# Setup phase rescheduled: sine tables, transposed coefficients, row scales and first group statistics reassigned across engines

A Trainium2 kernel in raw Bass, reviewed for correctness before it was run.

## The reference

~~~python
import numpy as np
import jax
import jax.numpy as jnp
def _softmax(x, axis=-1):
    return jax.nn.softmax(x, axis=axis)
def _gelu(x):
    return jax.nn.gelu(x, approximate=True)
def _silu(x):
    return jax.nn.silu(x)
def _sigmoid(x):
    return jax.nn.sigmoid(x)
def _layernorm(x, axis=-1, eps=1e-5):
    m = jnp.mean(x, axis=axis, keepdims=True)
    v = jnp.var(x, axis=axis, keepdims=True)
    return (x - m) / jnp.sqrt(v + eps)
def _scatter_add(tgt, idx, src, axis=0):
    return tgt.at[idx].add(src)
def _segment_sum(src, seg, n):
    return jax.ops.segment_sum(src, seg, n)
kernel_name = 'mk_conv_preact_d1_conv_nchw128_13a5b9'
def setup_inputs(seed: int = 0):
    np.random.seed(seed)
    _w = jnp.asarray
    def _rec_inputs():
        import jax
        import jax.numpy as jnp
        _gk = jax.random.key(seed)
        x = -0.0003929 + 0.9999 * jax.random.normal(jax.random.fold_in(_gk, 1), (2, 128, 256, 256), jnp.float32)
        return x
    x = _rec_inputs()
    def _L0_conv_setup():
        import jax, jax.numpy as jnp
        import numpy as np
        H, N, LMAX, KCH = (128, 64, 256, 2)
        def _ssm_kernel(A_re, A_im, C_re, C_im, log_dt, L):
            A = A_re + 1j * A_im
            C = C_re + 1j * C_im
            dt = jnp.exp(log_dt)
            dtA = dt[:, None] * A
            K = C * (jnp.exp(dtA) - 1.0) / A
            vand = jnp.exp(dtA[:, :, None] * jnp.arange(L, dtype=dtA.real.dtype))
            return 2.0 * jnp.einsum('chn,hnl->chl', K, vand).real
        def _bidir_pad(k, L_in):
            k0, k1 = (k[:1], k[1:])
            fwd = jnp.pad(k0, ((0, 0), (0, 0), (0, L_in)))
            bwd = jnp.pad(k1[..., ::-1], ((0, 0), (0, 0), (L_in, 0)))
            return fwd + bwd
        key = jax.random.key(seed)
        ks = jax.random.split(key, 8)
        B, L1, L2 = (2, 256, 256)
        u = jax.random.normal(ks[0], (B, H, L1, L2), jnp.float32)
        D = jax.random.normal(ks[1], (1, H), jnp.float32)
        def kparams(k_c, k_ci, k_dt):
            A_re = -0.5 * jnp.ones((H, N), jnp.float32)
            A_im = jnp.pi * jnp.broadcast_to(jnp.arange(N, dtype=jnp.float32), (H, N))
            C_re = jax.random.normal(k_c, (KCH, H, N), jnp.float32) * 0.5 ** 0.5
            C_im = jax.random.normal(k_ci, (KCH, H, N), jnp.float32) * 0.5 ** 0.5
            log_dt = jax.random.uniform(k_dt, (H,), jnp.float32, minval=np.log(0.001), maxval=np.log(0.1))
            return (A_re, A_im, C_re, C_im, log_dt)
        A_re0, A_im0, C_re0, C_im0, log_dt0 = kparams(ks[2], ks[3], ks[4])
        A_re1, A_im1, C_re1, C_im1, log_dt1 = kparams(ks[5], ks[6], ks[7])
        return {'u': u, 'D': D, 'A_re0': A_re0, 'A_im0': A_im0, 'C_re0': C_re0, 'C_im0': C_im0, 'log_dt0': log_dt0, 'A_re1': A_re1, 'A_im1': A_im1, 'C_re1': C_re1, 'C_im1': C_im1, 'log_dt1': log_dt1}
    _L0_conv_all = _L0_conv_setup()
    _L0_conv_in = {k: v for k, v in _L0_conv_all.items() if k in ('D', 'A_re0', 'A_im0', 'C_re0', 'C_im0', 'log_dt0', 'A_re1', 'A_im1', 'C_re1', 'C_im1', 'log_dt1', )}
    del _L0_conv_all
    return {
        "x": x,
        "L0_conv_D": _L0_conv_in["D"],
        "L0_conv_A_re0": _L0_conv_in["A_re0"],
        "L0_conv_A_im0": _L0_conv_in["A_im0"],
        "L0_conv_C_re0": _L0_conv_in["C_re0"],
        "L0_conv_C_im0": _L0_conv_in["C_im0"],
        "L0_conv_log_dt0": _L0_conv_in["log_dt0"],
        "L0_conv_A_re1": _L0_conv_in["A_re1"],
        "L0_conv_A_im1": _L0_conv_in["A_im1"],
        "L0_conv_C_re1": _L0_conv_in["C_re1"],
        "L0_conv_C_im1": _L0_conv_in["C_im1"],
        "L0_conv_log_dt1": _L0_conv_in["log_dt1"],
    }
def reference(x, L0_conv_D, L0_conv_A_re0, L0_conv_A_im0, L0_conv_C_re0, L0_conv_C_im0, L0_conv_log_dt0, L0_conv_A_re1, L0_conv_A_im1, L0_conv_C_re1, L0_conv_C_im1, L0_conv_log_dt1):
    import jax
    import jax.numpy as jnp
    def _L0_conv_ref(u, D, A_re0, A_im0, C_re0, C_im0, log_dt0, A_re1, A_im1, C_re1, C_im1, log_dt1):
        import jax, jax.numpy as jnp
        import numpy as np
        H, N, LMAX, KCH = (128, 64, 256, 2)
        def _ssm_kernel(A_re, A_im, C_re, C_im, log_dt, L):
            A = A_re + 1j * A_im
            C = C_re + 1j * C_im
            dt = jnp.exp(log_dt)
            dtA = dt[:, None] * A
            K = C * (jnp.exp(dtA) - 1.0) / A
            vand = jnp.exp(dtA[:, :, None] * jnp.arange(L, dtype=dtA.real.dtype))
            return 2.0 * jnp.einsum('chn,hnl->chl', K, vand).real
        def _bidir_pad(k, L_in):
            k0, k1 = (k[:1], k[1:])
            fwd = jnp.pad(k0, ((0, 0), (0, 0), (0, L_in)))
            bwd = jnp.pad(k1[..., ::-1], ((0, 0), (0, 0), (L_in, 0)))
            return fwd + bwd
        B, _, L1, L2 = u.shape
        Lk1, Lk2 = (min(L1, LMAX), min(L2, LMAX))
        k1 = _bidir_pad(_ssm_kernel(A_re0, A_im0, C_re0, C_im0, log_dt0, Lk1), L1)
        k2 = _bidir_pad(_ssm_kernel(A_re1, A_im1, C_re1, C_im1, log_dt1, Lk2), L2)
        P1, P2 = (L1 + Lk1, L2 + Lk2)
        u_f = jnp.fft.rfftn(u, s=(P1, P2), axes=(-2, -1))
        kf1 = jnp.fft.fft(k1, n=P1, axis=-1)
        kf2 = jnp.fft.rfft(k2, n=P2, axis=-1)
        k_f = jnp.einsum('chm,chn->chmn', kf1, kf2)
        y_f = jnp.einsum('bhmn,chmn->bchmn', u_f, k_f)
        y = jnp.fft.irfftn(y_f, s=(P1, P2), axes=(-2, -1))[..., :L1, :L2]
        y = y + jnp.einsum('bhxy,ch->bchxy', u, D)
        return y.reshape(B, -1, L1, L2)
    def _gn(v, G=32, eps=1e-5):
        B_, C_, H_, W_ = v.shape
        g = v.reshape(B_, G, C_ // G, H_, W_)
        m = jnp.mean(g, axis=(2, 3, 4), keepdims=True)
        s = jnp.var(g, axis=(2, 3, 4), keepdims=True)
        return ((g - m) / jnp.sqrt(s + eps)).reshape(v.shape)
    def _ln_c(v, eps=1e-6):
        m = jnp.mean(v, axis=1, keepdims=True)
        s = jnp.var(v, axis=1, keepdims=True)
        return (v - m) / jnp.sqrt(s + eps)
    def _ln_t(v, eps=1e-5):
        m = jnp.mean(v, axis=-1, keepdims=True)
        s = jnp.var(v, axis=-1, keepdims=True)
        return (v - m) / jnp.sqrt(s + eps)
    def _to_tokens(v):
        B_, C_, H_, W_ = v.shape
        return v.reshape(B_, C_, H_ * W_).transpose(0, 2, 1)
    def _from_tokens(t, like):
        B_, C_, H_, W_ = like.shape
        return t.transpose(0, 2, 1).reshape(B_, C_, H_, W_)
    x = x + _L0_conv_ref(_gn(x), L0_conv_D, L0_conv_A_re0, L0_conv_A_im0, L0_conv_C_re0, L0_conv_C_im0, L0_conv_log_dt0, L0_conv_A_re1, L0_conv_A_im1, L0_conv_C_re1, L0_conv_C_im1, L0_conv_log_dt1)
    return x
_drawn_inputs = setup_inputs
def setup_inputs(seed=0):
    import zlib
    import numpy as np
    out = dict(_drawn_inputs(seed))
    spreads = {'L0_conv_A_re0': (-0.5, 0.2), 'L0_conv_A_re1': (-0.5, 0.2)}
    factors = {}
    for name, (base, spread) in spreads.items():
        noise = np.random.default_rng([zlib.crc32(name.encode()), seed]).standard_normal(out[name].shape)
        drawn = base * np.exp(spread * noise) if base else spread * noise
        out[name] = jnp.asarray(drawn.astype(out[name].dtype))
    for name, factor in factors.items():
        out[name] = (out[name] * factor).astype(out[name].dtype)
    return out
~~~

## The kernel before

This version passed the check below.

Parts that the change does not touch are left out, as marked.

~~~python
import math
from contextlib import ExitStack
import concourse.bass as bass
from concourse import mybir
ALU = mybir.AluOpType
ACT = mybir.ActivationFunctionType
AX = mybir.AxisListType
F32 = mybir.dt.float32
F16 = mybir.dt.float16
I32 = mybir.dt.int32
P = 128
B, C, L = 2, 128, 256
N = 64
GC = 4
G = C // GC
UNITS = G * B
PAIRS = UNITS * 2
LOW, HIGH = 32, 8
U_SCALE = 64.0
T_SCALE = float(2 ** 15)
Z_SCALE = 2.0 ** -15
Y_SCALE = 1.0 / (U_SCALE * T_SCALE * Z_SCALE * T_SCALE)
GN_EPS = 1e-5
TINY = 1e-30
MAGIC = 1.5 * 2 ** 23
TWO_PI = 2.0 * math.pi
# ... lines 27 to 31 left out
SPLIT_LEAD = 3
VAR_LEAD = 4
MEAN_LEAD = 8
STAT_LEAD = 12
BODY = 16
W_COLS = L + 2
def conv_block(nc, x, D, A_re, A_im, C_re, C_im, log_dt, out):
    x_v = x.rearrange("b (g c) (p s) w -> b g p c (s w)", c=GC, s=2)
    out_v = out.rearrange("b (g c) (p s) w -> b g p c (s w)", c=GC, s=2)
    v_dram = nc.dram_tensor("v_rows", [C, 4, 2 * L], F16, kind="Internal")
    y_dram = nc.dram_tensor("y_factor", [2, C // 2], F32, kind="Internal")
    ctx = ExitStack()
    with ctx:
        def sb(name, shape, dt=F32, where=ctx):
            return where.enter_context(nc.sbuf_tensor(name, shape, dt))
        def pb(name, shape, where=ctx):
            return where.enter_context(nc.psum_tensor(name, shape, F32))
        def sem(name):
            return ctx.enter_context(nc.semaphore(name))
        x_lo = sb("x_lo", [P, 4, GC, 2 * L])
        W = sb("W", [P, 2, GC * 4, W_COLS], F16)
# ... lines 53 to 141 left out
        s_turned = sem("turned_in_sbuf")
        s_kturn = sem("k_turned_in_psum")
        s_kturned = sem("k_turned_in_sbuf")
        s_mod = sem("moduli_ready")
        s_turns = sem("scalar_turns_ready")
        s_pturns = sem("pool_turns_ready")
        s_whole = sem("whole_turns_ready")
        s_frac = sem("fractions_ready")
        s_sine = sem("sines_ready")
        s_tab = [sem(f"tables_ready_axis{a}") for a in range(2)]
        s_ptab = sem("pool_tables_ready")
        s_fpool = sem("pool_fractions_ready")
        s_swap = sem("exchanged_in_psum")
        s_ga = sem("g_a_ready")
        s_g = sem("g_ready")
        s_mode = sem("mode_sums_in_psum")
        s_gb = sem("mode_sums_in_sbuf")
        s_rows = sem("rows_in_psum")
        s_g32 = sem("rows_in_sbuf")
        s_g32b = sem("backward_rows_in_sbuf")
        s_hi = sem("v_hi_ready")
        s_l1 = sem("absolute_sums_ready")
        s_l1v = sem("vector_absolute_sums_ready")
        s_v16 = sem("v_rows_ready")
        s_vout = [sem(f"v_rows_stored{e}") for e in range(2)]
        s_yout = sem("y_factor_stored")
        s_wfirst = sem("first_toeplitz_half_loaded")
        s_mean1 = sem("group1_means_in_psum")
        s_ybc = sem("y_factor_broadcast")
        x_loaded = [sem(f"x_loaded{i}") for i in range(8)]
        w_loaded = [sem(f"w_loaded{i}") for i in range(2)]
        stored = [sem(f"stored{i}") for i in range(4)]
        bn_done = sem("bn_done")
# ... lines 175 to 195 left out
        TURNS = PAIRS // BODY
# ... lines 197 to 218 left out
        def _(sp):
            with nc.allow_non_contiguous_dma(reason="two numbers per channel"):
                for a in range(2):
                    sp.dma_start(ldt[:, a:a + 1], log_dt[a].rearrange("(h o) -> h o", o=1)).then_inc(s_ldt, 16)
            for a in range(2):
                sp.dma_start(a_in[:, 0, a, :], A_re[a]).then_inc(s_a, 16)
                sp.dma_start(a_in[:, 1, a, :], A_im[a]).then_inc(s_a, 16)
            for a in range(2):
                sp.dma_start(c_in[:, 0, :, a, :], C_re[a].rearrange("c h n -> h c n")).then_inc(s_c, 16)
                sp.dma_start(c_in[:, 1, :, a, :], C_im[a].rearrange("c h n -> h c n")).then_inc(s_c, 16)
            def load_x(v, g):
                sp.dma_start(x_tile(v), x_v[v % 2, g]).then_inc(x_loaded[v], 16)
            def w_rows(g, first, last):
                return bass.AP(v_dram, g * (GC * 4 * 2 * L) + first * (2 * L), [[2, P], [2 * L, last - first], [1, W_COLS]])
            def load_w(slot, g):
                sp.dma_start(W[:, slot, :, :], w_rows(g, 0, GC * 4)).then_inc(w_loaded[slot], 16)
            load_x(0, 0)
            sp.dma_start(d_bc[:, :], D.partition_broadcast(P)).then_inc(s_dbc, 16)
            for v in range(1, 4):
                load_x(v, v // 2)
            sp.wait_ge(s_mode, 1)
            load_x(4, 2)
            load_x(5, 2)
            v_rows = v_dram.ap().rearrange("(e h) r m -> e h (r m)", e=2)
            for e in range(2):
                sp.wait_ge(s_v16, 2 * e + 3)
                sp.dma_start(v_rows[e], v16[:, 2 * e:2 * e + 2, :, :].rearrange("h a l m -> h (a l m)")
                             ).then_inc(s_vout[e], 16)
                if e == 0:
                    with nc.allow_non_contiguous_dma(reason="one number per channel"):
                        sp.dma_start(y_dram.ap().rearrange("e h -> h e"), yf[:, :]).then_inc(s_yout, 16)
            sp.wait_ge(s_vout[0], 16)
            sp.dma_start(W[:, 0, 0:8, :], w_rows(0, 0, 8)).then_inc(s_wfirst, 16)
            sp.dma_start(W[:, 0, 8:16, :], w_rows(0, 8, 16)).then_inc(w_loaded[0], 16)
            sp.wait_ge(s_yout, 16)
            sp.dma_start(y_bc[:, :], y_dram.ap().rearrange("e h -> (e h)").partition_broadcast(P)
                         ).then_inc(s_ybc, 16)
            load_x(6, 3)
            load_w(1, 1)
            load_x(7, 3)
            sp.wait_ge(s_vout[1], 16)
            def store(it, v):
                sp.wait_ge(y_free, it * (2 * BODY) + 4 * v + 6)
                sp.dma_start(out_v[v % 2, it * 4 + v // 2], t_sb[:, v % 4, :, :]).then_inc(stored[v % 4], 16)
            def unit(it, v, first, last):
                if not last:
                    sp.wait_ge(u_done, it * BODY + 2 * v + 2)
                    sp.wait_ge(t_done, it * BODY + 2 * v + 2)
                    load_x(v, it * 4 + 4 + v // 2)
                if v or not first:
                    store(it, v - 1)
                if v % 2 == 0 and not (first and v == 0) and not (last and v == 6):
                    sp.wait_ge(s2_done, it * (2 * BODY) + 4 * v)
                    load_w((v // 2 + 1) % 2, it * 4 + v // 2 + 1)
            for v in range(8):
                unit(0, v, True, False)
            with sp.Fori(1, TURNS - 1) as it:
                for v in range(8):
                    unit(it, v, False, False)
# ... lines 278 to 280 left out
            for v in range(4):
                sp.wait_ge(stored[v], 32 * TURNS)
        @block.gpsimd
        def _(pool):
# ... lines 285 to 294 left out
            def after(*instructions):
                for ins in instructions:
                    ins.then_inc(s_k, 1)
                count[0] += len(instructions)
                pool.wait_ge(s_k, count[0])
            def tt(out, a, b, op):
                return pool.tensor_tensor(out, a, b, op)
            k = [kw[:, i, :] for i in range(12)]
# ... lines 303 to 308 left out
            pool.wait_ge(s_a, 64)
            after(tt(k[0], a_re, a_re, ALU.mult), tt(k[1], a_im, a_im, ALU.mult))
            after(tt(k[2], k[0], k[1], ALU.add))
            pool.tensor_scalar(k[2], k[2], 0.5, 0.0, ALU.mult, ALU.add).then_inc(s_den, 1)
            pool.wait_ge(s_c, 64)
            after(tt(kc[:, 0], c_re, both(a_re), ALU.mult), tt(kc[:, 1], c_im, both(a_im), ALU.mult),
                  tt(kc[:, 2], c_re, both(a_im), ALU.mult), tt(kc[:, 3], c_im, both(a_re), ALU.mult))
            after(tt(kc[:, 4], kc[:, 0], kc[:, 1], ALU.add), tt(kc[:, 5], kc[:, 2], kc[:, 3], ALU.subtract))
            pool.wait_ge(s_turned, 1)
            pool.wait_ge(s_phase, 2)
            pool.nop(nofuse=True)
            for c in (2, 4):
                for i in range(8):
                    pool.tensor_scalar(tab[:, 8 * c + i, :], turned[:, 0:2, :].rearrange("p a h -> p (a h)"),
                                       float(8 * (c - 1) + i), phase[:, 0:1], ALU.mult, ALU.add).then_inc(s_pturns, 1)
            pool.wait_ge(s_rden, 1)
            after(tt(kc[:, 4], kc[:, 4], both(k[2]), ALU.mult),
                  tt(kc[:, 5], kc[:, 5], both(k[2]), ALU.mult))
            for c in (1, 2):
                pool.wait_ge(s_whole, c)
                part = tab[:, 8 * c:8 * c + 8, :]
                tt(part, part, whole[:, c % 2], ALU.subtract).then_inc(s_fpool, 1)
            pool.wait_ge(s_sin, 1)
            after(tt(k[3], sinh[:, :], sinh[:, :], ALU.mult))
            after(pool.tensor_scalar(k[3], k[3], -2.0, 0.0, ALU.mult, ALU.add))
            pool.wait_ge(s_em, 2)
            after(tt(k[4], ep[:, :], k[3], ALU.mult), tt(k[5], ep[:, :], sin1[:, :], ALU.mult))
            after(tt(k[4], k[4], em[:, :], ALU.add))
            after(tt(kc[:, 0], kc[:, 4], both(k[4]), ALU.mult), tt(kc[:, 1], kc[:, 5], both(k[5]), ALU.mult),
                  tt(kc[:, 2], kc[:, 5], both(k[4]), ALU.mult), tt(kc[:, 3], kc[:, 4], both(k[5]), ALU.mult))
            part = [kc[:, i].rearrange("p c (a n) -> p (c a) n", a=2) for i in range(4)]
            after(tt(srcs[:, 6:10, 0, :], part[0], part[1], ALU.add), tt(srcs[:, 10:14, 0, :], part[2], part[3], ALU.subtract))
            pool.tensor_scalar(srcs[:, 6:10, 1, :], srcs[:, 6:10, 0, :], -1.0, 0.0, ALU.mult, ALU.add).then_inc(s_ksrc, 1)
            pool.tensor_copy(srcs[:, 10:14, 1, :], srcs[:, 10:14, 0, :]).then_inc(s_ksrc, 1)
            pool.wait_ge(s_frac, 3)
            pool.wait_ge(s_kturned, 2)
            for a in range(2):
                cols = slice(a * P, a * P + P)
                pool.wait_ge(s_tab[a], 1)
                for c in range(2):
                    k_a = turned[:, 6 + 2 * c + a, :]
                    tt(g_a[:, c, :, cols], tab[:, 0:HIGH, cols],
                       k_a.unsqueeze(1).to_broadcast([P, HIGH, P]), ALU.mult).then_inc(s_ga, 1)
                if a == 0:
                    for c in (3, 4):
                        pool.wait_ge(s_sine, c + 1)
                        tt(tab[:, 8 * c:8 * c + 8, P:2 * P], tab[:, 8 * c:8 * c + 8, P:2 * P],
                           mod_lo[:, 8 * c - 8:8 * c, P:2 * P], ALU.mult).then_inc(s_ptab, 1)
            pool.wait_ge(s_dbc, 16)
            def newton(it, j):
                if j % 4 == 0 and exists(it, j + VAR_LEAD):
                    gg = (j + VAR_LEAD) // 4
                    q, n = gg % 2, it * 4 + gg
                    m, r = negm[:, q, :], nw[:, q, 6:8]
                    d = d_grp[:, q, :].unsqueeze(1).to_broadcast([P, 2, GC])
# ... lines 364 to 370 left out
                    pool.wait_ge(nw_done, n * 6 + 2)
                    pool.nop(nofuse=True)
                    pool.tensor_scalar(nw[:, q, 4:6], nw[:, q, 2:4], -0.5, 1.5, ALU.mult, ALU.add).then_inc(nw_done, 1)
                    pool.wait_ge(nw_done, n * 6 + 3)
                    pool.tensor_tensor(r, nw[:, q, 4:6], r0[:, q, :], ALU.mult).then_inc(nw_done, 1)
# ... lines 376 to 386 left out
                    pool.tensor_scalar(u_coef[:, gg % 4, :, :], nw[:, q, 6:10].rearrange("p (c u) -> p c u", c=2),
                                       U_SCALE, None, ALU.mult).then_inc(coef_done, 1)
            def split(it, j):
                if exists(it, j + SPLIT_LEAD):
                    jj = j + SPLIT_LEAD
# ... lines 392 to 399 left out
                    for c in (2 * (jj % 2), 2 * (jj % 2) + 1):
                        ins = pool.tensor_scalar(t_sb[:, v % 4, c, :], x_tile(v)[:, c, :],
                                                 t_coef[:, k, 0, b, c:c + 1], t_coef[:, k, 1, b, c:c + 1],
                                                 ALU.mult, ALU.add)
                    ins.then_inc(t_done, 1)
            def y_factors(it, j):
                if j % 4 == 3 and exists(it, j + 1):
# ... lines 407 to 409 left out
            def step(it, j):
# ... lines 411 to 413 left out
                y_factors(it, j)
            newton(0, -VAR_LEAD)
            for j in (-3, -2, -1):
                split(0, j)
            pool.wait_ge(s_ybc, 16)
            run_steps(pool, step)
        @block.scalar
        def _(act):
# ... lines 422 to 424 left out
            def copy_turned(rows):
                for r, e in rows:
                    act.activation(turned[:, r:e, :], p_turn[:, r // 4, 128 * (r % 4):128 * (r % 4) + 128 * (e - r)]
                                   .rearrange("p (r h) -> p r h", h=P), ACT.Copy).then_inc(s_turned, 1)
            act.wait_ge(s_turn, 1)
            copy_turned(((0, 4), (4, 6)))
            act.wait_ge(s_turned, 2)
            x_t = turned[:, 4:6, :].rearrange("p a h -> p (a h)")
            for b in range(HIGH):
                act.activation(mod_hi[:, b, :], x_t, ACT.Exp, scale=float(LOW * b)).then_inc(s_mod, 1)
            act.wait_ge(s_phase, 2)
            for b in range(16, 24):
                act.activation(tab[:, HIGH + b, :], turned[:, 0:2, :].rearrange("p a h -> p (a h)"),
                               ACT.Identity, scale=float(b), bias=phase[:, 0:1]).then_inc(s_turns, 1)
            for b in range(LOW):
                act.activation(mod_lo[:, b, :], x_t, ACT.Exp, scale=float(b)).then_inc(s_mod, 1)
            for c in range(5):
                if c in (1, 2):
                    act.wait_ge(s_fpool, c)
                else:
                    act.wait_ge(s_frac, max(c - 1, 1))
                part = tab[:, 8 * c:8 * c + 8, :]
                act.activation(part, part, ACT.Sin, scale=TWO_PI).then_inc(s_sine, 1)
                if c == 3:
                    act.wait_ge(s_kturn, 1)
                    for i in range(2):
                        act.activation(turned[:, 6 + 4 * i:10 + 4 * i, :].rearrange("p r h -> p (r h)"),
                                       p_kturn[:, 512 * i:512 * i + 512], ACT.Copy).then_inc(s_kturned, 1)
            def root(it, j):
                if j % 4 == 0 and exists(it, j + VAR_LEAD):
                    gg = (j + VAR_LEAD) // 4
                    q, n = gg % 2, it * 4 + gg
                    ps = 8 * ((gg + 1) % 2)
                    act.wait_ge(stat_ps, n + 2)
                    act.activation(ve[:, q, :], st_ps[:, ps + 4:ps + 6], ACT.Identity, bias=eps_gn[:, 0:1]
                                   ).then_inc(ve_done, 1)
                    act.wait_ge(ve_done, n + 1)
                    act.activation(sd[:, q, :], ve[:, q, :], ACT.Sqrt).then_inc(sd_done, 1)
            def deviation(it, j):
                if j % 4 == 0 and exists(it, j + MEAN_LEAD):
                    gg = (j + MEAN_LEAD) // 4
                    q, n = gg % 2, it * 4 + gg
                    means = st_ps[:, 8 * q:8 * q + 4].rearrange("p (u s) -> p u s", s=2)[:, :, 0]
                    act.wait_ge(stat_ps, n + 1)
                    act.activation(negm[:, q, :], means, ACT.Copy, scale=-1.0).then_inc(negm_done, 1)
                    act.wait_ge(negm_done, n + 1)
                    for u in range(2):
# ... lines 472 to 474 left out
                    for u in range(2):
                        act.activation(st[:, 1 - q, 4 + u:5 + u], sq[:, q, u:u + 1], ACT.Identity,
                                       bias=st[:, q, 2 * u + 1:2 * u + 2]).then_inc(dev_done, 1)
            def split(it, j):
                if exists(it, j + SPLIT_LEAD):
                    jj = j + SPLIT_LEAD
# ... lines 481 to 490 left out
                    act.wait_ge(s1_done, least(m - 3))
                    act.activation(xh[:, jj % 4], u_sb[:, jj % 4], ACT.Copy).then_inc(xh_done, 1)
            def z_hi(it, j):
                if exists(it, j + 1):
# ... lines 495 to 498 left out
                    act.activation(zh[:, z], z_ps[:, z].rearrange("p i (a r t) -> p (i a) t r", a=2, t=2)
                                   [:, :, ::-1, ::-1], ACT.Copy, scale=Z_SCALE).then_inc(zh_done, 1)
            def step(it, j):
                root(it, j)
                if not (isinstance(it, int) and BODY * it + j < 0):
                    split(it, j)
                z_hi(it, j)
                deviation(it, j)
            deviation(0, -MEAN_LEAD)
            act.wait_ge(s_mode, 1)
            act.activation(gb, p_mode[:, :, :], ACT.Copy).then_inc(s_gb, 1)
            root(0, -VAR_LEAD)
            act.wait_ge(s_mean1, 1)
            deviation(0, -VAR_LEAD)
            act.wait_ge(s_rows, 2)
            for dst, src in row_parts(1):
                act.activation(dst, src, ACT.Copy).then_inc(s_g32b, 1)
            act.wait_ge(s_g32, 2)
            act.wait_ge(s_g32b, 2)
            for r in range(2):
                if r:
                    act.wait_ge(s_l1, r)
                act.activation(gabs, g32[:, r, :], ACT.Abs, accum_out=l1[:, r:r + 1]).then_inc(s_l1, 1)
            act.wait_ge(s_v16, 1)
            for r in range(4):
                act.activation(v16[:, r, 0, :], g32[:, r, :], ACT.Copy, scale=rl1[:, r:r + 1]).then_inc(s_hi, 1)
            for j in (-3, -2, -1):
                split(0, j)
            run_steps(act, step)
        @block.tensor
        def _(pe):
            def partition_sums(it, j):
                if j % 4 == 0 and exists(it, j + VAR_LEAD) or j == -MEAN_LEAD:
                    gg = (j + MEAN_LEAD) // 4
                    q, n = gg % 2, it * 4 + gg
                    if exists(it, j + MEAN_LEAD):
                        pe.wait_ge(agg_done, n * 2 + 2)
                    if exists(it, j + VAR_LEAD):
                        pe.wait_ge(dev_done, n * 4)
                    pe.matmul(st_ps[:, 8 * q:8 * q + 6], ones[:, :], st[:, q, :], start=True, stop=True
                              ).then_inc(stat_ps, 1)
            def first_product(it, j):
                if exists(it, j + 1):
                    jj = j + 1
                    w = jj // 4 % 2
                    if isinstance(it, int) and it == 0 and jj == 0:
                        pe.wait_ge(s_wfirst, 16)
                    elif isinstance(it, int) and it == 0 and jj == 1:
                        pe.wait_ge(w_loaded[0], 16)
                    elif jj % 4 == 0:
                        pe.wait_ge(w_loaded[w], it * 32 + 16 * (jj // 8) + 16)
                    pe.wait_ge(xl_done, it * BODY + j + 2)
                    for i in range(2):
                        row = 4 * (2 * (jj % 2) + i)
                        for t in range(2):
                            n_mm = 0
                            for s in range(2):
                                for u, half in ((xh, 0), (xh, 1), (xl, 0)):
                                    ins = pe.matmul(z_ps[:, jj % 2, i, L * t:L * t + L], u[:, jj % 4, 2 * i + s, t, :],
                                                    W[:, w, row + half, s:s + L], start=n_mm == 0, stop=n_mm == 5)
                                    n_mm += 1
                    ins.then_inc(s1_done, 1)
            def second_product(it, j):
                if exists(it, j):
                    w = j // 4 % 2
                    pe.wait_ge(zl_done, it * BODY + j + 1)
                    for i in range(2):
                        row = 4 * (2 * (j % 2) + i) + 2
                        pe.wait_ge(y_free, it * (2 * BODY) + 2 * j + i + 1)
                        for s in range(2):
                            n_mm = 0
                            for t in range(2):
                                for z, half in ((zh, 0), (zh, 1), (zl, 0)):
                                    ins = pe.matmul(y_ps[:, i, L * s:L * s + L], z[:, j % 2, 2 * i + t, s, :],
                                                    W[:, w, row + half, t:t + L], start=n_mm == 0, stop=n_mm == 5)
                                    n_mm += 1
                        ins.then_inc(s2_done, 1)
            pe.wait_ge(s_const, 6)
            pe.wait_ge(s_srcs, 4)
            for r in range(6):
                ins = pe.transpose(p_turn[:, r // 4, 128 * (r % 4):128 * (r % 4) + 128],
                                   srcs[:, r].rearrange("p a n -> p (a n)"), ident[:, :])
            ins.then_inc(s_turn, 1)
            pe.wait_ge(s_ksrc, 2)
            for r in range(8):
                ins = pe.transpose(p_kturn[:, 128 * r:128 * r + 128],
                                   srcs[:, 6 + r].rearrange("p a n -> p (a n)"), ident[:, :])
            ins.then_inc(s_kturn, 1)
            pe.wait_ge(s_turned, 2)
            for a in range(2):
                pe.wait_ge(s_tab[a], 1)
                for i in range(2):
                    ins = pe.matmul(p_turn[:, 2 * a + i, :].rearrange("p (b h) -> p b h", h=P), swap[:, :],
                                    tab[:, 4 * i:4 * i + 4, a * P:a * P + P], start=True, stop=True)
                ins.then_inc(s_swap, 1)
            pe.wait_ge(s_kturned, 2)
            for a in range(2):
                pe.wait_ge(s_tab[a], 5 if a == 0 else 3)
                if a == 1:
                    pe.wait_ge(s_ptab, 2)
                pe.wait_ge(s_g, a + 1)
                for h in range(C):
                    q, hs = 32 * (2 * a + h // (C // 2)), h % (C // 2)
                    ins = pe.matmul(p_mode[q:q + 32, hs, :], tab[:, HIGH:, a * P + h],
                                    g_b[:, :, :, a * P + h], start=True, stop=True)
            ins.then_inc(s_mode, 1)
            pe.wait_ge(s_st, 1)
            partition_sums(0, -MEAN_LEAD)
            pe.wait_ge(dev_done, 4)
            pe.matmul(st_ps[:, 12:14], ones[:, :], st[:, 1, 4:6], start=True, stop=True).then_inc(stat_ps, 1)
            pe.wait_ge(s_gb, 1)
            for c in range(2):
                for a in range(HIGH):
                    ins = pe.transpose(p_rows[:, c, a, :], gb[:, :, c, a], ident[:, :])
                ins.then_inc(s_rows, 1)
            pe.wait_ge(agg_done, 4)
            pe.wait_ge(ve_done, 1)
            pe.matmul(st_ps[:, 8:12], ones[:, :], st[:, 1, 0:4], start=True, stop=True).then_inc(s_mean1, 1)
            pe.wait_ge(s_g32b, 2)
            pe.wait_ge(s_g32, 2)
            def step(it, j):
                partition_sums(it, j)
                first_product(it, j)
                second_product(it, j)
            run_steps(pe, step)
        @block.vector
        def _(dve):
            count = [0]
            def chain(ins):
                count[0] += 1
                ins.then_inc(s_v, 1)
                dve.wait_ge(s_v, count[0])
            def exp_parts(src, res, power, w):
                k, r = w
                chain(dve.tensor_scalar(r, src, -87.0, 88.0, ALU.max, ALU.min))
                chain(dve.tensor_scalar(k, r, 1.0 / math.log(2.0), MAGIC, ALU.mult, ALU.add))
                chain(dve.tensor_scalar(k, k, MAGIC, None, ALU.subtract))
# ... lines 636 to 639 left out
                for f in (720.0, 120.0, 24.0, 6.0, 2.0, 1.0):
                    chain(dve.scalar_tensor_tensor(res, res, 1.0 / f, r, ALU.add, ALU.mult))
            def sums(it, j):
                if exists(it, j + STAT_LEAD):
                    jj = j + STAT_LEAD
# ... lines 645 to 654 left out
            def root_reciprocal(it, j):
                if j % 4 == 0 and exists(it, j + VAR_LEAD):
                    gg = (j + VAR_LEAD) // 4
                    dve.wait_ge(sd_done, it * 4 + gg + 1)
                    dve.reciprocal(r0[:, gg % 2, :], sd[:, gg % 2, :]).then_inc(rec_done, 1)
            w0, w1, w2 = (wk[:, i, :] for i in range(3))
            dve.memset(phase[0:N, :], 0.25).then_inc(s_phase, 1)
            dve.memset(phase[N:P, :], 0.0).then_inc(s_phase, 1)
            dve.memset(st[:, 0, 4:6], 0.0).then_inc(s_st, 1)
            dve.wait_ge(s_ldt, 32)
            exp_parts(ldt[:, :], dt[:, :], dt_pow[:, :], (wk[:, 0, 0:2], wk[:, 1, 0:2]))
            chain(dve.scalar_tensor_tensor(dt[:, :], dt[:, :], 1.0, dt_pow[:, :], ALU.add, ALU.mult))
            dve.wait_ge(s_a, 64)
            for a in range(2):
                dve.tensor_scalar(xz[:, a * N:a * N + N], a_in[:, 0, a, :], dt[:, a:a + 1], None, ALU.mult)
                dve.tensor_scalar(th[:, 0, a * N:a * N + N], a_in[:, 1, a, :], dt[:, a:a + 1], None, ALU.mult)
                chain(dve.tensor_scalar(th[:, 1, a * N:a * N + N], a_in[:, 1, a, :], dt[:, a:a + 1], float(LOW),
                                        ALU.mult, ALU.mult))
            chain(dve.tensor_scalar(turns[:, :, :], th[:, :, :], 1.0 / TWO_PI, MAGIC, ALU.mult, ALU.add))
            chain(dve.tensor_scalar(turns[:, :, :], turns[:, :, :], MAGIC, None, ALU.subtract))
            chain(dve.scalar_tensor_tensor(tau[:, :, :], turns[:, :, :], -TP1, th[:, :, :], ALU.mult, ALU.add))
            chain(dve.scalar_tensor_tensor(tau[:, :, :], turns[:, :, :], -TP2, tau[:, :, :], ALU.mult, ALU.add))
            chain(dve.scalar_tensor_tensor(tau[:, :, :], turns[:, :, :], -TP3, tau[:, :, :], ALU.mult, ALU.add))
            chain(dve.tensor_scalar(tau[:, :, :], tau[:, :, :], 1.0 / TWO_PI, -0.5, ALU.mult, ALU.max))
            dve.tensor_scalar(tau[:, :, :], tau[:, :, :], 0.5, None, ALU.min).then_inc(s_tau, 1)
            dve.wait_ge(s_tau, 1)
            for h in range(2):
                dve.tensor_copy(srcs[:, 0:4, h, :], tau[:, :, :].rearrange("p l (a n) -> p (l a) n", a=2)
                                ).then_inc(s_srcs, 1)
                dve.tensor_copy(srcs[:, 4:6, h, :], xz[:, :].rearrange("p (a n) -> p a n", a=2)
                                ).then_inc(s_srcs, 1)
            dve.wait_ge(s_den, 1)
            dve.reciprocal(kw[:, 2, :], kw[:, 2, :]).then_inc(s_rden, 1)
            for j in (-12, -11):
                sums(0, j)
            dve.wait_ge(s_turned, 1)
            dve.wait_ge(s_phase, 2)
            for c in range(5):
                part = tab[:, 8 * c:8 * c + 8, :]
                if c < 2:
                    src = turned[:, (2 if c == 0 else 0):(4 if c == 0 else 2), :].rearrange("p a h -> p (a h)")
                    for b in range(8):
                        ins = dve.tensor_scalar(tab[:, 8 * c + b, :], src, float(b),
                                                phase[:, 0:1], ALU.mult, ALU.add)
                    chain(ins)
                elif c == 3:
                    dve.wait_ge(s_turns, 8)
                else:
                    dve.wait_ge(s_pturns, 4 * c)
                if c > 2:
                    dve.wait_ge(s_fpool, c - 2)
                ins = dve.tensor_scalar(whole[:, c % 2], part, MAGIC, MAGIC, ALU.add, ALU.subtract)
                if c in (1, 2):
                    ins.then_inc(s_whole, 1)
                else:
                    chain(ins)
                    dve.tensor_tensor(part, part, whole[:, c % 2], ALU.subtract).then_inc(s_frac, 1)
                if c == 2:
                    exp_parts(xz[:, :], em[:, :], w2, (w0, w1))
                    chain(dve.tensor_tensor(em[:, :], em[:, :], w2, ALU.mult))
                    dve.tensor_tensor(ep[:, :], em[:, :], w2, ALU.add).then_inc(s_em, 1)
                    dve.nop(nofuse=True)
                    dve.scalar_tensor_tensor(em[:, :], w2, -1.0, em[:, :], ALU.add, ALU.add
                                             ).then_inc(s_em, 1)
            e_x = p_turn[:, :, :].rearrange("p (a i) (b h) -> p a (i b) h", a=2, h=P)
            dve.wait_ge(s_mod, 40)
            for a in range(2):
                cols = slice(a * P, a * P + P)
                for c in range(5 if a == 0 else 3):
                    dve.wait_ge(s_sine, c + 1)
                    part = tab[:, 8 * c:8 * c + 8, cols]
                    m = mod_hi[:, :, cols] if c == 0 else mod_lo[:, 8 * c - 8:8 * c, cols]
                    dve.tensor_tensor(part, part, m, ALU.mult).then_inc(s_tab[a], 1)
                if a == 0:
                    dve.wait_ge(s_tab[0], 5)
                else:
                    dve.wait_ge(s_ptab, 2)
                dve.wait_ge(s_swap, a + 1)
                dve.wait_ge(s_kturned, 2)
                for c in range(2):
                    k_b = turned[:, 10 + 2 * c + a, :]
                    ins = dve.tensor_tensor(g_b[:, c, :, cols], e_x[:, a, :, :],
                                            k_b.unsqueeze(1).to_broadcast([P, HIGH, P]), ALU.mult)
                chain(ins)
                dve.wait_ge(s_ga, 2 * a + 2)
                dve.tensor_tensor(g_b[:, :, :, cols], g_b[:, :, :, cols], g_a[:, :, :, cols], ALU.add
                                  ).then_inc(s_g, 1)
            for j in range(-10, -4):
                sums(0, j)
            dve.wait_ge(s_rows, 1)
            for dst, src in row_parts(0):
                dve.tensor_copy(dst, src).then_inc(s_g32, 1)
            root_reciprocal(0, -VAR_LEAD)
            dve.wait_ge(s_g32, 2)
            dve.wait_ge(s_g32b, 2)
            for r in (2, 3):
                dve.tensor_reduce(l1[:, r:r + 1], g32[:, r, :], AX.X, ALU.add, apply_absolute_value=True
                                  ).then_inc(s_l1v, 1)
            dve.wait_ge(s_l1, 2)
            dve.wait_ge(s_l1v, 2)
            chain(dve.tensor_scalar(l1[:, :], l1[:, :], TINY, None, ALU.max))
            chain(dve.reciprocal(rl1[:, :], l1[:, :]))
            chain(dve.tensor_scalar(rl1[:, :], rl1[:, :], T_SCALE, None, ALU.mult))
            l1_v = l1[:, :].rearrange("p (e x) -> p x e", e=2)
            dve.scalar_tensor_tensor(yf[:, :], l1_v[:, 0, :], Y_SCALE, l1_v[:, 1, :], ALU.mult, ALU.mult
                                     ).then_inc(s_v16, 1)
            for r in range(4):
                dve.wait_ge(s_hi, r + 1)
                dve.scalar_tensor_tensor(v16[:, r, 1, :], g32[:, r, :], rl1[:, r:r + 1], v16[:, r, 0, :],
                                         ALU.mult, ALU.subtract).then_inc(s_v16, 1)
            dve.engine_nop().then_inc(y_free, 2)
            for j in (-4, -3, -2):
                sums(0, j)
            def z_lo(it, j):
                if exists(it, j + 1):
                    k = (j + 1) % 2
                    dve.wait_ge(zh_done, it * BODY + j + 2)
                    z_v = z_ps[:, k].rearrange("p i (a r t) -> p (i a) t r", a=2, t=2)
                    for s in range(2):
                        ins = dve.scalar_tensor_tensor(zl[:, k, :, s, :], z_v[:, :, 1 - s, ::-1], Z_SCALE,
                                                       zh[:, k, :, s, :], ALU.mult, ALU.subtract)
                    ins.then_inc(zl_done, 1)
            def results(it, j):
                if exists(it, j):
# ... lines 779 to 781 left out
                    for i in range(2):
# ... lines 783 to 786 left out
                        dve.scalar_tensor_tensor(t_v, y_v, y_grp[:, k, c:c + 1], t_v,
                                                 ALU.mult, ALU.add).then_inc(y_free, 1)
            def step(it, j):
                sums(it, j)
                root_reciprocal(it, j)
                z_lo(it, j)
# ... lines 793 to 795 left out
_INS = ["x", "L0_conv_D", "L0_conv_A_re0", "L0_conv_A_re1", "L0_conv_A_im0", "L0_conv_A_im1",
        "L0_conv_C_re0", "L0_conv_C_re1", "L0_conv_C_im0", "L0_conv_C_im1",
        "L0_conv_log_dt0", "L0_conv_log_dt1"]
def kernel(**inputs):
# ... lines 800 to 804 left out
    for name in _INS:
        a = np.ascontiguousarray(inputs[name])
        arrays[f"in_{name}"] = a
        args.append(nc.dram_tensor(f"in_{name}", a.shape, mybir.dt.from_np(a.dtype), kind="ExternalInput").ap())
    out = nc.dram_tensor("out", (B, C, L, L), F32, kind="ExternalOutput").ap()
# ... lines 810 to 814 left out
~~~

## The change

The change shortens the setup before the main loop. VectorE computes the exponential factors early, takes the fractional parts of four of the five table chunks and copies the transposed coefficients out of PSUM. ScalarE evaluates the sines in the order 0, 2, 3, 1, 4, so that GpSimd can do chunk 1 late. The row scales are computed per channel half, so the first half of `v16` can be finished and stored sooner. The first group's partition sums move into the mode matmuls, and the second group's deviation moves behind the `v16` high parts.

~~~diff
--- before.py
+++ after.py
@@ -161,8 +161,10 @@
         s_g32b = sem("backward_rows_in_sbuf")
         s_hi = sem("v_hi_ready")
         s_l1 = sem("absolute_sums_ready")
         s_l1v = sem("vector_absolute_sums_ready")
+        s_rl1 = sem("scales_of_v_ready")
+        s_yf = sem("y_factor_ready")
         s_v16 = sem("v_rows_ready")
         s_vout = [sem(f"v_rows_stored{e}") for e in range(2)]
         s_yout = sem("y_factor_stored")
         s_wfirst = sem("first_toeplitz_half_loaded")
@@ -240,12 +242,13 @@
             load_x(4, 2)
             load_x(5, 2)
             v_rows = v_dram.ap().rearrange("(e h) r m -> e h (r m)", e=2)
             for e in range(2):
-                sp.wait_ge(s_v16, 2 * e + 3)
+                sp.wait_ge(s_v16, 2 * e + 2)
                 sp.dma_start(v_rows[e], v16[:, 2 * e:2 * e + 2, :, :].rearrange("h a l m -> h (a l m)")
                              ).then_inc(s_vout[e], 16)
                 if e == 0:
+                    sp.wait_ge(s_yf, 1)
                     with nc.allow_non_contiguous_dma(reason="one number per channel"):
                         sp.dma_start(y_dram.ap().rearrange("e h -> h e"), yf[:, :]).then_inc(s_yout, 16)
             sp.wait_ge(s_vout[0], 16)
             sp.dma_start(W[:, 0, 0:8, :], w_rows(0, 0, 8)).then_inc(s_wfirst, 16)
@@ -323,12 +326,8 @@
                                        float(8 * (c - 1) + i), phase[:, 0:1], ALU.mult, ALU.add).then_inc(s_pturns, 1)
             pool.wait_ge(s_rden, 1)
             after(tt(kc[:, 4], kc[:, 4], both(k[2]), ALU.mult),
                   tt(kc[:, 5], kc[:, 5], both(k[2]), ALU.mult))
-            for c in (1, 2):
-                pool.wait_ge(s_whole, c)
-                part = tab[:, 8 * c:8 * c + 8, :]
-                tt(part, part, whole[:, c % 2], ALU.subtract).then_inc(s_fpool, 1)
             pool.wait_ge(s_sin, 1)
             after(tt(k[3], sinh[:, :], sinh[:, :], ALU.mult))
             after(pool.tensor_scalar(k[3], k[3], -2.0, 0.0, ALU.mult, ALU.add))
             pool.wait_ge(s_em, 2)
@@ -339,9 +338,12 @@
             part = [kc[:, i].rearrange("p c (a n) -> p (c a) n", a=2) for i in range(4)]
             after(tt(srcs[:, 6:10, 0, :], part[0], part[1], ALU.add), tt(srcs[:, 10:14, 0, :], part[2], part[3], ALU.subtract))
             pool.tensor_scalar(srcs[:, 6:10, 1, :], srcs[:, 6:10, 0, :], -1.0, 0.0, ALU.mult, ALU.add).then_inc(s_ksrc, 1)
             pool.tensor_copy(srcs[:, 10:14, 1, :], srcs[:, 10:14, 0, :]).then_inc(s_ksrc, 1)
-            pool.wait_ge(s_frac, 3)
+            pool.wait_ge(s_whole, 1)
+            tt(tab[:, 8:16, :], tab[:, 8:16, :], whole[:, 1], ALU.subtract).then_inc(s_fpool, 1)
+            pool.wait_ge(s_frac, 4)
+            pool.wait_ge(s_fpool, 1)
             pool.wait_ge(s_kturned, 2)
             for a in range(2):
                 cols = slice(a * P, a * P + P)
                 pool.wait_ge(s_tab[a], 1)
@@ -349,10 +351,10 @@
                     k_a = turned[:, 6 + 2 * c + a, :]
                     tt(g_a[:, c, :, cols], tab[:, 0:HIGH, cols],
                        k_a.unsqueeze(1).to_broadcast([P, HIGH, P]), ALU.mult).then_inc(s_ga, 1)
                 if a == 0:
-                    for c in (3, 4):
-                        pool.wait_ge(s_sine, c + 1)
+                    for n, c in ((4, 1), (5, 4)):
+                        pool.wait_ge(s_sine, n)
                         tt(tab[:, 8 * c:8 * c + 8, P:2 * P], tab[:, 8 * c:8 * c + 8, P:2 * P],
                            mod_lo[:, 8 * c - 8:8 * c, P:2 * P], ALU.mult).then_inc(s_ptab, 1)
             pool.wait_ge(s_dbc, 16)
             def newton(it, j):
@@ -437,20 +439,15 @@
                 act.activation(tab[:, HIGH + b, :], turned[:, 0:2, :].rearrange("p a h -> p (a h)"),
                                ACT.Identity, scale=float(b), bias=phase[:, 0:1]).then_inc(s_turns, 1)
             for b in range(LOW):
                 act.activation(mod_lo[:, b, :], x_t, ACT.Exp, scale=float(b)).then_inc(s_mod, 1)
-            for c in range(5):
-                if c in (1, 2):
-                    act.wait_ge(s_fpool, c)
+            for c in (0, 2, 3, 1, 4):
+                if c == 1:
+                    act.wait_ge(s_fpool, 1)
                 else:
-                    act.wait_ge(s_frac, max(c - 1, 1))
+                    act.wait_ge(s_frac, max(c, 1))
                 part = tab[:, 8 * c:8 * c + 8, :]
                 act.activation(part, part, ACT.Sin, scale=TWO_PI).then_inc(s_sine, 1)
-                if c == 3:
-                    act.wait_ge(s_kturn, 1)
-                    for i in range(2):
-                        act.activation(turned[:, 6 + 4 * i:10 + 4 * i, :].rearrange("p r h -> p (r h)"),
-                                       p_kturn[:, 512 * i:512 * i + 512], ACT.Copy).then_inc(s_kturned, 1)
             def root(it, j):
                 if j % 4 == 0 and exists(it, j + VAR_LEAD):
                     gg = (j + VAR_LEAD) // 4
                     q, n = gg % 2, it * 4 + gg
@@ -507,23 +504,25 @@
             deviation(0, -MEAN_LEAD)
             act.wait_ge(s_mode, 1)
             act.activation(gb, p_mode[:, :, :], ACT.Copy).then_inc(s_gb, 1)
             root(0, -VAR_LEAD)
-            act.wait_ge(s_mean1, 1)
-            deviation(0, -VAR_LEAD)
             act.wait_ge(s_rows, 2)
             for dst, src in row_parts(1):
                 act.activation(dst, src, ACT.Copy).then_inc(s_g32b, 1)
             act.wait_ge(s_g32, 2)
             act.wait_ge(s_g32b, 2)
-            for r in range(2):
-                if r:
-                    act.wait_ge(s_l1, r)
+            for n, r in enumerate((1, 3)):
+                if n:
+                    act.wait_ge(s_l1, n)
                 act.activation(gabs, g32[:, r, :], ACT.Abs, accum_out=l1[:, r:r + 1]).then_inc(s_l1, 1)
-            act.wait_ge(s_v16, 1)
             for r in range(4):
+                if r % 2 == 0:
+                    act.wait_ge(s_rl1, r // 2 + 1)
                 act.activation(v16[:, r, 0, :], g32[:, r, :], ACT.Copy, scale=rl1[:, r:r + 1]).then_inc(s_hi, 1)
-            for j in (-3, -2, -1):
+            split(0, -3)
+            act.wait_ge(s_mean1, 1)
+            deviation(0, -VAR_LEAD)
+            for j in (-2, -1):
                 split(0, j)
             run_steps(act, step)
         @block.tensor
         def _(pe):
@@ -573,8 +572,9 @@
                                                     W[:, w, row + half, t:t + L], start=n_mm == 0, stop=n_mm == 5)
                                     n_mm += 1
                         ins.then_inc(s2_done, 1)
             pe.wait_ge(s_const, 6)
+            pe.wait_ge(s_st, 1)
             pe.wait_ge(s_srcs, 4)
             for r in range(6):
                 ins = pe.transpose(p_turn[:, r // 4, 128 * (r % 4):128 * (r % 4) + 128],
                                    srcs[:, r].rearrange("p a n -> p (a n)"), ident[:, :])
@@ -597,14 +597,14 @@
                 if a == 1:
                     pe.wait_ge(s_ptab, 2)
                 pe.wait_ge(s_g, a + 1)
                 for h in range(C):
+                    if a == 1 and h == C // 2:
+                        partition_sums(0, -MEAN_LEAD)
                     q, hs = 32 * (2 * a + h // (C // 2)), h % (C // 2)
                     ins = pe.matmul(p_mode[q:q + 32, hs, :], tab[:, HIGH:, a * P + h],
                                     g_b[:, :, :, a * P + h], start=True, stop=True)
             ins.then_inc(s_mode, 1)
-            pe.wait_ge(s_st, 1)
-            partition_sums(0, -MEAN_LEAD)
             pe.wait_ge(dev_done, 4)
             pe.matmul(st_ps[:, 12:14], ones[:, :], st[:, 1, 4:6], start=True, stop=True).then_inc(stat_ps, 1)
             pe.wait_ge(s_gb, 1)
             for c in range(2):
@@ -684,10 +684,13 @@
                 dve.tensor_copy(srcs[:, 4:6, h, :], xz[:, :].rearrange("p (a n) -> p a n", a=2)
                                 ).then_inc(s_srcs, 1)
             dve.wait_ge(s_den, 1)
             dve.reciprocal(kw[:, 2, :], kw[:, 2, :]).then_inc(s_rden, 1)
-            for j in (-12, -11):
-                sums(0, j)
+            exp_parts(xz[:, :], em[:, :], w2, (w0, w1))
+            chain(dve.tensor_tensor(em[:, :], em[:, :], w2, ALU.mult))
+            dve.tensor_tensor(ep[:, :], em[:, :], w2, ALU.add).then_inc(s_em, 1)
+            dve.nop(nofuse=True)
+            dve.scalar_tensor_tensor(em[:, :], w2, -1.0, em[:, :], ALU.add, ALU.add).then_inc(s_em, 1)
             dve.wait_ge(s_turned, 1)
             dve.wait_ge(s_phase, 2)
             for c in range(5):
                 part = tab[:, 8 * c:8 * c + 8, :]
@@ -700,35 +703,40 @@
                 elif c == 3:
                     dve.wait_ge(s_turns, 8)
                 else:
                     dve.wait_ge(s_pturns, 4 * c)
-                if c > 2:
-                    dve.wait_ge(s_fpool, c - 2)
-                ins = dve.tensor_scalar(whole[:, c % 2], part, MAGIC, MAGIC, ALU.add, ALU.subtract)
-                if c in (1, 2):
-                    ins.then_inc(s_whole, 1)
+                if c == 1:
+                    dve.tensor_scalar(whole[:, 1], part, MAGIC, MAGIC, ALU.add, ALU.subtract).then_inc(s_whole, 1)
                 else:
-                    chain(ins)
-                    dve.tensor_tensor(part, part, whole[:, c % 2], ALU.subtract).then_inc(s_frac, 1)
-                if c == 2:
-                    exp_parts(xz[:, :], em[:, :], w2, (w0, w1))
-                    chain(dve.tensor_tensor(em[:, :], em[:, :], w2, ALU.mult))
-                    dve.tensor_tensor(ep[:, :], em[:, :], w2, ALU.add).then_inc(s_em, 1)
-                    dve.nop(nofuse=True)
-                    dve.scalar_tensor_tensor(em[:, :], w2, -1.0, em[:, :], ALU.add, ALU.add
-                                             ).then_inc(s_em, 1)
+                    chain(dve.tensor_scalar(whole[:, 0], part, MAGIC, MAGIC, ALU.add, ALU.subtract))
+                    dve.tensor_tensor(part, part, whole[:, 0], ALU.subtract).then_inc(s_frac, 1)
+                    dve.wait_ge(s_frac, max(c, 1))
+            dve.wait_ge(s_kturn, 1)
+            for i in range(2):
+                dve.tensor_copy(turned[:, 6 + 4 * i:10 + 4 * i, :].rearrange("p r h -> p (r h)"),
+                                p_kturn[:, 512 * i:512 * i + 512]).then_inc(s_kturned, 1)
             e_x = p_turn[:, :, :].rearrange("p (a i) (b h) -> p a (i b) h", a=2, h=P)
             dve.wait_ge(s_mod, 40)
+            def table(a, c, n):
+                cols = slice(a * P, a * P + P)
+                dve.wait_ge(s_sine, n)
+                part = tab[:, 8 * c:8 * c + 8, cols]
+                m = mod_hi[:, :, cols] if c == 0 else mod_lo[:, 8 * c - 8:8 * c, cols]
+                dve.tensor_tensor(part, part, m, ALU.mult).then_inc(s_tab[a], 1)
+            table(0, 0, 1)
+            table(0, 2, 2)
+            table(1, 0, 1)
+            table(0, 3, 3)
+            table(0, 1, 4)
+            table(0, 4, 5)
             for a in range(2):
                 cols = slice(a * P, a * P + P)
-                for c in range(5 if a == 0 else 3):
-                    dve.wait_ge(s_sine, c + 1)
-                    part = tab[:, 8 * c:8 * c + 8, cols]
-                    m = mod_hi[:, :, cols] if c == 0 else mod_lo[:, 8 * c - 8:8 * c, cols]
-                    dve.tensor_tensor(part, part, m, ALU.mult).then_inc(s_tab[a], 1)
                 if a == 0:
                     dve.wait_ge(s_tab[0], 5)
                 else:
+                    table(1, 2, 2)
+                    table(1, 3, 3)
+                    dve.wait_ge(s_tab[1], 3)
                     dve.wait_ge(s_ptab, 2)
                 dve.wait_ge(s_swap, a + 1)
                 dve.wait_ge(s_kturned, 2)
                 for c in range(2):
@@ -738,31 +746,33 @@
                 chain(ins)
                 dve.wait_ge(s_ga, 2 * a + 2)
                 dve.tensor_tensor(g_b[:, :, :, cols], g_b[:, :, :, cols], g_a[:, :, :, cols], ALU.add
                                   ).then_inc(s_g, 1)
-            for j in range(-10, -4):
+            for j in range(-12, -4):
                 sums(0, j)
             dve.wait_ge(s_rows, 1)
             for dst, src in row_parts(0):
                 dve.tensor_copy(dst, src).then_inc(s_g32, 1)
             root_reciprocal(0, -VAR_LEAD)
             dve.wait_ge(s_g32, 2)
             dve.wait_ge(s_g32b, 2)
-            for r in (2, 3):
+            for r in (0, 2):
                 dve.tensor_reduce(l1[:, r:r + 1], g32[:, r, :], AX.X, ALU.add, apply_absolute_value=True
                                   ).then_inc(s_l1v, 1)
-            dve.wait_ge(s_l1, 2)
-            dve.wait_ge(s_l1v, 2)
-            chain(dve.tensor_scalar(l1[:, :], l1[:, :], TINY, None, ALU.max))
-            chain(dve.reciprocal(rl1[:, :], l1[:, :]))
-            chain(dve.tensor_scalar(rl1[:, :], rl1[:, :], T_SCALE, None, ALU.mult))
-            l1_v = l1[:, :].rearrange("p (e x) -> p x e", e=2)
-            dve.scalar_tensor_tensor(yf[:, :], l1_v[:, 0, :], Y_SCALE, l1_v[:, 1, :], ALU.mult, ALU.mult
-                                     ).then_inc(s_v16, 1)
+                e = slice(r, r + 2)
+                dve.wait_ge(s_l1v, r // 2 + 1)
+                dve.wait_ge(s_l1, r // 2 + 1)
+                chain(dve.tensor_scalar(l1[:, e], l1[:, e], TINY, None, ALU.max))
+                chain(dve.reciprocal(rl1[:, e], l1[:, e]))
+                dve.tensor_scalar(rl1[:, e], rl1[:, e], T_SCALE, None, ALU.mult).then_inc(s_rl1, 1)
             for r in range(4):
                 dve.wait_ge(s_hi, r + 1)
                 dve.scalar_tensor_tensor(v16[:, r, 1, :], g32[:, r, :], rl1[:, r:r + 1], v16[:, r, 0, :],
                                          ALU.mult, ALU.subtract).then_inc(s_v16, 1)
+                if r == 1:
+                    l1_v = l1[:, :].rearrange("p (e x) -> p x e", e=2)
+                    dve.scalar_tensor_tensor(yf[:, :], l1_v[:, 0, :], Y_SCALE, l1_v[:, 1, :], ALU.mult, ALU.mult
+                                             ).then_inc(s_yf, 1)
             dve.engine_nop().then_inc(y_free, 2)
             for j in (-4, -3, -2):
                 sums(0, j)
             def z_lo(it, j):
~~~

## The check

The check is the build for the chip, then a run in the instruction-level simulator with its race detector on. The run must end, and the outputs must be finite and agree with the reference within bounds. The ways it can end:

A. it passes
B. a data race: two accesses to the same memory (SBUF, PSUM or DRAM) that nothing orders, a PSUM bank conflict among them
C. a semaphore race: a wait that different increments can meet, or an increment or clear that is not ordered with a wait and can change what the wait sees
D. deadlock or hang: instructions wait on each other for ever, whether the build finds the cycle, the simulator stops, or the run times out
E. NaN or inf turns up in an output or on the way
F. wrong values: finite, but they differ from the reference by more than the check allows
G. a read of memory that was never written or still holds another tile's data, or an access out of bounds
H. the build refuses the kernel: no space, an operand or instruction that the hardware rules do not allow, or a check of the builder such as low-precision accumulation
I. the chip stops the program with an error

## The review, before the run

**Fractions and `whole`.**
- VectorE writes `whole[:, 0]` for chunks 0, 2, 3 and 4. Each pass ends with `dve.wait_ge(s_frac, max(c, 1))`, giving 1, 2, 3, 4, so the slot is free before it is written again.
- `whole[:, 1]` is written once (`s_whole` 1) and read once by GpSimd (`s_fpool` 1).
- GpSimd waits for `s_frac` 4 and `s_fpool` 1 before writing `g_a`. If `g_a` shares memory with `whole`, as the old `s_frac` 3 wait suggests, every reader has finished.

**Sine order.**
- ScalarE runs chunks 0, 2, 3, 1, 4, so `s_sine` 1 to 5 mean those chunks in that order.
- Its input waits are `s_frac` 1, 2, 3, then `s_fpool` 1, then `s_frac` 4. Each names the right chunk.
- The `table` calls pass (0,1), (2,2), (3,3), (1,4), (4,5). GpSimd uses `((4, 1), (5, 4))`. All agree.

**Table counts.**
- `s_tab[0]` gets five increments. `s_tab[1]` gets three, from chunks 0, 2 and 3. `s_ptab` gets two, from chunks 1 and 4. All ten half-chunks are covered once, and PE's waits of 5, 3 and 2 match.
- Chunk 0 comes first on both axes, so `s_tab[a] >= 1` still means what the exchange matmul and `g_a` need.
- `g_b` may lie over `mod_lo`. VectorE now reads chunk 3's moduli for axis 1, and the added `dve.wait_ge(s_tab[1], 3)` covers that. `s_ptab` 2 covers GpSimd's reads.
- `s_mod` 40 reaches GpSimd through `s_tab[0]`.

**Coefficients in PSUM.**
- VectorE waits `s_kturn` 1, and two copies raise `s_kturned` to 2. PE and GpSimd wait for 2.
- The axis 1 exchange can now overlap VectorE's read of `e_x[:, 0]`. The exchange writes `p_turn` banks 2 and 3, and the read is of banks 0 and 1.

**Partition sums inside the mode loop.**
- PE stops at axis 1, channel 64, for `agg_done` 2. VectorE runs those sums right after `s_g` 2, needing only the early x loads, so there is no cycle.
- The `s_st` wait was moved ahead, so `st[:, 0, 4:6]` is initialised.
- ScalarE may read `st_ps` while PE writes `p_mode`. The Trainium skill's PSUM page makes sharing a bank and quadrant an error. `p_mode` has 64 × 16 fp32 values, exactly two full banks. The old code wrote `st_ps` while `p_mode` was still live, so `st_ps` lies elsewhere.
- Each matmul here has start and stop set, so no accumulation group is interrupted.

**Row scales.**
- VectorE reduces rows 0 and 2, ScalarE rows 1 and 3. For half e, VectorE waits for e+1 on both `s_l1v` and `s_l1`.
- ScalarE waits `s_rl1` 1 before row 0 and 2 before row 2. VectorE's low parts follow through `s_hi`.
- `s_v16` now counts rows only, and SP waits 2 and 4. `yf` has its own `s_yf`, and its `l1` inputs are chained.
- The second use of `gabs` waits for `s_l1` 1.

**Delayed deviation.**
- `split(0, -3)` needs group 0's coefficients, which come through `root(0, -VAR_LEAD)`, the VectorE reciprocal and `newton`. None needs `deviation(0, -VAR_LEAD)`.
- PE's next `partition_sums` waits `dev_done` 8, so `st_ps[:, 8:12]` survives.
- VectorE rewrites `st[:, 1]` only around step 1, after a `zh_done` that follows the deviation on ScalarE.

**Early exponentials.** `xz` is complete after `s_tau`, the `wk` scratch is free after the chained `dt` work, and GpSimd still waits `s_em` 2. The skill's VectorE page says program order alone does not make a dependent read safe. The new dependent reads use `chain` or a semaphore wait.

**Least trusted place.** The memory behind `gabs` is not shown. ScalarE now writes `v16` row 0 after `s_rl1` 1, which does not cover the row 3 `Abs`. That matters only if `gabs` lies over `v16`, and their different dtypes make this unlikely.

Chances: A 86%, B 6%, C 1%, D 3%, E 1%, F 1%, G 1%, H 1%, I 0%.

Forecast: A

## The result

The version passed the check.

## Which parts matter

Each of these was run through the same check:

- the change without its part at lines 327 to 354 (from `for c in (1, 2):`) of the kernel before: deadlocked ("DeadlockException: Deadlock detected! / simulate(): machine quiescent with 37 timeline(s) still parked — deadlock: /   core 0 I-1262: parked on SemWait { wait: SyncWait { sync_type: semaphore, id: 166, ant_name: Some("partition_sums_in_psum"), wait_mode: sem_ge_imm, wait_value: Some(1), wait_reg: None }, receive_overhead_ns: 8 }")
- the change without its part at lines 441 to 525 (from `for c in range(5):`) of the kernel before: deadlocked ("DeadlockException: Deadlock detected! / simulate(): machine quiescent with 27 timeline(s) still parked — deadlock: /   core 0 I-1255: parked on SemWait { wait: SyncWait { sync_type: semaphore, id: 129, ant_name: Some("pool_fractions_ready"), wait_mode: sem_ge_imm, wait_value: Some(2), wait_reg: None }, receive_overhead_ns: 8 }")

## Why

The change holds because each engine's new increments match the new waits on the other engines, and because one sine order is used by all three engines that count it.

**Fraction counts.** In code order on GpSimd, the subtract of chunk 1 stands after the two instructions that raise `s_ksrc`. It waits `pool.wait_ge(s_whole, 1)`, and VectorE raises `s_whole` once, in its `c == 1` pass. ScalarE asks only for `act.wait_ge(s_fpool, 1)`. The other four chunks use `whole[:, 0]`, and `dve.wait_ge(s_frac, max(c, 1))` frees that slot each time.

Two runs decide this part.

- **GpSimd's part left out.** The old loop over `(1, 2)` stands before the `s_ksrc` instructions, and its second wait is for `s_whole` 2, which VectorE never reaches.
  - On PE, `pe.wait_ge(s_ksrc, 2)` stands before the mode loop, which now contains `partition_sums(0, -MEAN_LEAD)`. On ScalarE, `deviation(0, -MEAN_LEAD)` stands after all the sines.
  - So GpSimd waits on VectorE's missing increment, PE waits on GpSimd and ScalarE waits on PE. The printed wait for `partition_sums_in_psum` 1 fits ScalarE's `act.wait_ge(stat_ps, n + 1)` with `n` = 0. The line that names that semaphore is left out, so this match is an inference.
- **ScalarE's part left out.** GpSimd's single subtract raises `s_fpool` to 1. The old sine loop passes at `c` = 1 and then waits for 2 at `c` = 2. The printed wait for `pool_fractions_ready` 2 is that wait.

**Sine order.** ScalarE runs `for c in (0, 2, 3, 1, 4)`. VectorE's `table(0, 2, 2)`, `table(0, 3, 3)`, `table(0, 1, 4)` and GpSimd's `((4, 1), (5, 4))` use positions in that order. Had `c + 1` been kept for chunk 1, VectorE could have multiplied it before its sine (not run).

**Table halves.** Axis 1 is split into chunks 0, 2, 3 on VectorE and 1, 4 on GpSimd. PE's waits `s_tab[1]` 3 and `s_ptab` 2 cover them. A chunk given to both engines, or to neither, would spoil `tab` (not run).

**Statistics in PSUM.** The printed views give `p_turn` four banks, `p_kturn` two and `p_mode` two. The allocation lines are left out, so an overlap of `st_ps` with that memory has to be considered. The earlier kernel wrote `st_ps` before ScalarE read `p_mode`, so `p_mode` is ruled out. The new write follows `pe.wait_ge(s_kturned, 2)` and the `s_g` wait of 2, after which VectorE has read both `p_kturn` and `p_turn`.

**Row scales.** Taking `yf` out of `s_v16` leaves four increments against waits of 2 and 4. The old wait of `2 * e + 3` would ask for 5 in the second trip and never be met (not run). Rows 0 and 2 on VectorE and rows 1 and 3 on ScalarE pair up, so half `e` needs `e + 1` on both `s_l1v` and `s_l1`.

**Not settled.** Both runs stop at the fraction counts, although the parts left out hold more than those counts. No run isolates the moved deviation, the moved exponentials, the row scales or the PSUM order. The lines that place `gabs`, `st_ps`, `g_a` and `g_b` in memory are left out. Whether the setup became shorter is not shown.

## On a chip

ScalarE's reads of `st_ps` may now run beside PE's remaining `p_mode` writes. By the Trainium skill's PSUM page, two engines in one bank and quadrant at the same time raise an error, and a colliding read mostly returns wrong data. The check counts a PSUM bank conflict as a data race and reported none. By the code the two lie in different memory, but the allocation lines are left out and no chip run is shown.

## The review in hindsight

The forecast of A was right. The step that the runs bear on is the count "`whole[:, 1]` is written once (`s_whole` 1) and read once by GpSimd (`s_fpool` 1)"; the check that "`s_sine` 1 to 5 mean those chunks in that order" agrees with the code, but no run tests it. Both runs with a part left out fail on those fraction counts, `s_whole` in one and `s_fpool` in the other.

One argument stopped short. For the moved statistics it concluded "so `st_ps` lies elsewhere", which rules out `p_mode` but says nothing of `p_turn`. An overlap of `st_ps` with `p_turn` was not considered. The `s_g` wait of 2 closes it, and the review did not use it there.

The least trusted place, `gabs`, was dismissed on differing dtypes, which orders nothing. The pass shows no race was reported there, but not where `gabs` lies.

## What to carry to other kernels

When a step moves from one engine to another, recount every semaphore on both sides. A producer that now gives one increment hangs a consumer that still waits for two on a semaphore that nothing else raises, as both runs with a part left out show. The parked wait that gets printed may stand several engines away from the missing increment, so trace back from it in code order until a count cannot be reached.
